# A change to a kernel

A Trainium2 kernel in Tile for eight cores. Each change is traced through the code before it is run; then its result is given, and at the end why.

## The inputs

From the reference program:

~~~python
kernel_name = 'mk_early_fusion_d1_tok_img768_r4_5a510f'
~~~

The reference program's inputs, by name, type and shape, before any split over the cores:

~~~text
x: bfloat16 [32, 3, 96, 96]
txt: bfloat16 [32, 77, 192]
L0_tok_offset_w: bfloat16 [512, 3, 16, 16]
L0_tok_offset_b: bfloat16 [512]
L0_tok_dconv_w: bfloat16 [192, 3, 16, 16]
L0_tok_bn_gamma: bfloat16 [192]
L0_tok_bn_beta: bfloat16 [192]
L0_attn_W_qkv: bfloat16 [192, 576]
L0_attn_b_qkv: bfloat16 [576]
L0_ffn_slots: bfloat16 [64, 192]
L0_ffn_scale: bfloat16 [64]
L0_ffn_fc1_weight: bfloat16 [64, 192, 768]
L0_ffn_fc1_bias: bfloat16 [64, 768]
L0_ffn_fc2_weight: bfloat16 [64, 768, 192]
L0_ffn_fc2_bias: bfloat16 [64, 192]
L0_ffn_norm_weight: bfloat16 [192]
~~~

## The kernel

This version passes the check below.

~~~python
import numpy as np
import ml_dtypes
import concourse.bass as bass
from concourse import mybir
from concourse.libnrt import PhysicalAddress
from concourse.replica_groups import get_dma_mask_from_physical, logical_to_physical_core_id
BF = mybir.dt.bfloat16
F32 = mybir.dt.float32
I32 = mybir.dt.int32
ACT = mybir.ActivationFunctionType
ALU = mybir.AluOpType
AX = mybir.AxisListType
ENG = mybir.EngineType
GROUPS = [list(range(8))]
CORES = ("core_a", "core_b", "hbm")
NB = 4
R = 2
XP = 100
TXT = 77
WP = 96
IMG = 36
T = IMG + TXT
D = 192
D1 = D + 1
EPS = 1e-5
LOGEXP = "natural_log_exp_and_others"
GELU = "gelu_and_others"
def input_shard_spec():
    return {
        "x": (CORES, None, None, None),
        "txt": (CORES, None, None),
        "L0_ffn_fc1_weight": (CORES, None, None),
        "L0_ffn_fc1_bias": (CORES, None),
        "L0_ffn_fc2_weight": (CORES, None, None),
        "L0_ffn_fc2_bias": (CORES, None),
    }
C_ID, C_SEL, C_NSEL, C_MASK, C_PERM = 0, 128, 224, 320, 320 + T
C_END = C_PERM + T + 1
def _constants():
    real = np.array([(i % 6) * 6 + i // 6 for i in range(IMG)] + list(range(IMG, T)))
    t, s = real[:, None], real[None, :]
    mask = np.where(s >= t, np.float32(0.99) ** np.maximum(s - t, 0).astype(np.float32), 0.0) / np.sqrt(np.float32(D))
    c = np.zeros((128, C_END), dtype=np.float32)
    c[:, :128] = np.eye(128)
    c[:T, C_MASK:C_MASK + T] = mask
    for b in range(NB):
        for ho in range(6):
            for q in range(4):
                c[b * 24 + ho * 4 + q, C_SEL + q * 24 + ho * 4 + b] = 1.0
    c[:, C_NSEL:C_NSEL + 96] = -c[:, C_SEL:C_SEL + 96]
    c[np.arange(T), C_PERM + real] = 1.0
    return c.astype(ml_dtypes.bfloat16)
def kernel(tc, ins, outs):
    nc = tc.nc
    V, S, P, G = nc.vector, nc.scalar, nc.tensor, nc.gpsimd
    out = outs[0]
    x, txt = ins["x"], ins["txt"]
    consts_d = nc.inline_tensor(_constants(), name="consts")
    with tc.tile_pool(name="sb", bufs=1) as sb, \
            tc.tile_pool(name="wk", bufs=4) as wk, \
            tc.tile_pool(name="ps", bufs=1, space=bass.MemoryType.PSUM) as ps, \
            tc.tile_pool(name="hbm", bufs=1, space=bass.MemoryType.DRAM) as hbm, \
            tc.manual_schedule(engines={ENG.Activation, ENG.DVE, ENG.PE, ENG.SP, ENG.Pool}):
        def bank(n=512, dt=F32, parts=128, name="t"):
            return ps.tile([parts, n], dt, name=name, tag="t", bufs=3)
        def one(tag, n=512, parts=128):
            return ps.tile([parts, n], F32, name=tag, tag=tag)
        st = sb.tile([WP, 3, 768], BF, name="st")
        V.memset(st[:, :, 0:192], 0.0)
        V.memset(st[:, 2:3, 576:768], 0.0)
        G.memset(st[:, 0:2, 576:768], 0.0)
        zt = sb.tile([128, 512], BF, name="zt")
        V.memset(zt[:], 0.0)
        cst = sb.tile([128, C_END], BF, name="cst")
        ow = sb.tile([128, 4, 768], BF, name="ow")
        owd = [ins["L0_tok_offset_w"][i * 256:(i + 1) * 256].rearrange("(q o) c h w -> o q (c h w)", q=2) for i in range(2)]
        nc.sync.dma_start(out=ow[:, 0:2, :], in_=owd[0])
        nc.scalar.dma_start(out=cst[:, 0:C_NSEL], in_=consts_d[:, 0:C_NSEL])
        ident = cst[:, 0:128]
        mask = cst[:T, C_MASK:C_MASK + T]
        sel = cst[:WP, C_SEL:C_SEL + 96]
        nsel = cst[:WP, C_NSEL:C_NSEL + 96]
        perm = cst[:T, C_PERM:C_PERM + T + 1]
        for b in range(NB):
            eng = (nc.sync, nc.scalar)[b % 2]
            p0 = b * 24
            xb = x[b].rearrange("c h w -> c (h w)")
            src = bass.AP(tensor=xb.tensor, offset=xb[0:1, 2 * 96:2 * 96 + 1].offset, ap=[[384, 22], [9216, 3], [1, 768]])
            eng.dma_start(out=st[p0 + 1:p0 + 23], in_=src)
        xe = x.rearrange("b c h w -> b c (h w)")
        G.dma_start(out=st[0:WP:24, :, 192:768], in_=xe[:, :, 0:576])
        G.dma_start(out=st[23:WP:24, :, 0:576], in_=xe[:, :, 90 * 96:96 * 96])
        nc.sync.dma_start(out=ow[:, 2:4, :], in_=owd[1])
        S.preload_act_table_set(LOGEXP)
        owT = sb.tile([97, 8, 512], BF, name="owT")
        nc.sync.dma_start(out=cst[:, C_NSEL:], in_=consts_d[:, C_NSEL:])
        nc.sync.dma_start(out=owT[96:97, 0, :], in_=ins["L0_tok_offset_b"].rearrange("(a n) -> a n", a=1))
        ofz = sb.tile([128, 4, 6, WP], BF, name="ofz")
        G.memset(ofz[:], 0.0)
        txs = sb.tile([TXT, NB, D], BF, name="txs")
        nc.sync.dma_start(out=txs[:], in_=txt.rearrange("b t d -> t b d"))
        dw = sb.tile([96, 2, 768], BF, name="dw")
        nc.sync.dma_start(out=dw[:], in_=ins["L0_tok_dconv_w"].rearrange("(h o) c y x -> o h (c y x)", h=2))
        wq = sb.tile([97, 2, 577], BF, name="wq")
        G.memset(wq[96:97, 1, :], 0.0)
        nc.sync.dma_start(out=wq[:96, :, 0:576], in_=ins["L0_attn_W_qkv"].rearrange("(h p) n -> p h n", h=2))
        nc.sync.dma_start(out=wq[96:97, 0, 0:576], in_=ins["L0_attn_b_qkv"].rearrange("(a n) -> a n", a=1))
        htok = sb.tile([T, NB, D1], BF, name="htok")
        gb = sb.tile([96, 2, 2], BF, name="gb")
        nc.sync.dma_start(out=gb[:, 0, :], in_=ins["L0_tok_bn_gamma"].rearrange("(h p) -> p h", h=2))
        nc.sync.dma_start(out=gb[:, 1, :], in_=ins["L0_tok_bn_beta"].rearrange("(h p) -> p h", h=2))
        nw = sb.tile([T, D], BF, name="nw")
        nc.sync.dma_start(out=nw[:], in_=ins["L0_ffn_norm_weight"].rearrange("(a n) -> a n", a=1).to_broadcast([T, D]))
        b2 = sb.tile([8, D], BF, name="b2")
        nc.sync.dma_start(out=b2[:], in_=ins["L0_ffn_fc2_bias"][:, :])
        w1 = sb.tile([97, 8, 2, 768], BF, name="w1")
        w2 = sb.tile([128, 8, 6, D], BF, name="w2")
        nc.sync.dma_start(out=w1[96:97, :, 0, :], in_=ins["L0_ffn_fc1_bias"].rearrange("(a s) n -> a s n", a=1))
        for s in range(8):
            nc.sync.dma_start(out=w1[:96, s], in_=ins["L0_ffn_fc1_weight"][s].rearrange("(h p) o -> p h o", h=2))
        for s in range(8):
            nc.sync.dma_start(out=w2[:, s], in_=ins["L0_ffn_fc2_weight"][s].rearrange("(j p) o -> p j o", j=6))
        epsv = sb.tile([128, 10], F32, name="epsv")
        eps_at = {}
        def const(val):
            if val not in eps_at:
                eps_at[val] = len(eps_at)
                V.memset(epsv[:, eps_at[val]:eps_at[val] + 1], val)
            return eps_at[val]
        SQ = float(np.sqrt(192.0))
        for val in (0.0, -1.0, EPS, EPS * EPS / (1 + EPS), D * EPS, float(np.log(SQ)), 1e-30, float(np.log(1e5))):
            const(val)
        def rsqrt(dst, src, eps, np_, gain=1.0):
            i, g = const(eps), const(0.0 if gain == 1.0 else float(np.log(gain)))
            S.activation(dst, src, ACT.Ln, bias=epsv[:np_, i:i + 1])
            S.activation(dst, dst, ACT.Exp, scale=-0.5, bias=epsv[:np_, g:g + 1])
        def keep_warm(n, cols=512, tag="sacc0"):
            w = one(tag) if tag else bank()
            for _ in range(n):
                P.matmul(w[:, 0:cols], zt[:, 0:128], zt[:, 0:cols], start=True, stop=True, skip_group_check=True)
        ones = sb.tile([T, 128], BF, name="ones")
        V.memset(ones[:], 1.0)
        onef = sb.tile([128, 1], F32, name="onef")
        V.memset(onef[:], 1.0)
        XD = sb.tile([WP, 8, 3, XP], BF, name="XD")
        YD = sb.tile([WP, 7, 3, XP], BF, name="YD")
        XY = sb.tile([WP, 7, 3, XP], BF, name="XY")
        for t_ in (XD, YD):
            f = t_[:].rearrange("p r c w -> p (r c) w")
            V.memset(f[:, :, 0:R], 0.0)
            V.memset(f[:, :, R + 95:XP], 0.0)
        xT = sb.tile([97, 6, 2, 4, 24], BF, name="xT")
        G.memset(xT[96:97, :, 0, 0, :], 1.0)
        slots = sb.tile([64, D], BF, name="slots")
        G.dma_start(out=slots[:], in_=ins["L0_ffn_slots"][:, :])
        sscale = sb.tile([64, 1], BF, name="sscale")
        G.dma_start(out=sscale[:], in_=ins["L0_ffn_scale"].rearrange("(s a) -> s a", a=1))
        dwr = sb.tile([96, 2, 768], BF, name="dwr")
        xh = sb.tile([97, 2, NB, T], BF, name="xh")
        G.memset(xh[96:97, 0], 1.0)
        yr = sb.tile([97, 8, 2, 8, NB], BF, name="yr")
        G.memset(yr[96:97, :, 0], 1.0)
        wT = sb.tile([96, 8, D], BF, name="wT")
        qT = sb.tile([96, 2, NB, T], BF, name="qT")
        kT = sb.tile([96, 2, NB, T], BF, name="kT")
        s1 = sb.tile([TXT, 2, NB], F32, name="s1")
        v1 = sb.tile([TXT, NB], F32, name="v1")
        g1 = sb.tile([TXT, NB], F32, name="g1")
        n1 = sb.tile([TXT, NB], F32, name="n1")
        junk = sb.tile([T, D], BF, name="junk")
        xt1 = sb.tile([TXT, NB, D], BF, name="xt1")
        ssq = sb.tile([64, 1], F32, name="ssq")
        sj = sb.tile([64, D], BF, name="sj")
        sl = sb.tile([64, D], BF, name="sl")
        slT = sb.tile([96, 2, 64], BF, name="slT")
        nm = sb.tile([TXT, NB], F32, name="nm")
        txc = sb.tile([TXT, NB, D1], BF, name="txc", tag="owr")
        wm = sb.tile([97, 2], F32, name="wm")
        b2T = sb.tile([128, 2, 8], BF, name="b2T")
        nws = sb.tile([T, D], BF, name="nws")
        def conv_weights(k4):
            pt = bank(1024, BF)
            for k in range(4):
                for h in range(2):
                    P.transpose(pt[:96, k * 192 + h * 96:k * 192 + h * 96 + 96],
                                dwr[:, h, (k4 * 4 + k) * 96:(k4 * 4 + k + 1) * 96], ident[:96, :96])
            S.copy(wT[:, k4 * 4:k4 * 4 + 4].rearrange("p k o -> p (k o)"), pt[:96, :768])
        def text_stats(b):
            S.activation(junk[:TXT], txs[:, b], ACT.Square, accum_out=s1[:, 1, b:b + 1])
            S.activation(junk[:TXT], txs[:, b], ACT.Copy, accum_out=s1[:, 0, b:b + 1])
        def text_var():
            V.tensor_scalar(nm[:], s1[:, 0], -1.0 / D, None, op0=ALU.mult)
            V.tensor_mul(v1[:], nm[:], nm[:])
            V.scalar_tensor_tensor(v1[:], s1[:, 1], 1.0 / D, v1[:], op0=ALU.mult, op1=ALU.subtract)
            V.tensor_scalar(ssq[:], ssq[:], 1e-10, None, op0=ALU.max)
        def text_rstd():
            rsqrt(g1[:], v1[:], EPS, TXT)
            rsqrt(ssq[:], ssq[:], 0.0, 64)
        def text_bias():
            V.tensor_mul(n1[:], nm[:], g1[:])
            V.tensor_mul(ssq[:], ssq[:], sscale[:])
        def text_norm():
            for b in range(NB):
                S.activation(xt1[:, b], txs[:, b], ACT.Identity, scale=g1[:, b:b + 1], bias=n1[:, b:b + 1])
            S.activation(sl[:], slots[:], ACT.Copy, scale=ssq[:])
            S.mul(nws[:], nw[:], float((1.0 + EPS) ** -0.5))
        def text_centre():
            for b in range(NB):
                S.activation(txc[:, b, 0:D], txs[:, b], ACT.Identity, bias=nm[:, b:b + 1])
            S.mul(txc[:, :, D], nm[:], -1.0)
            nc.sync.dma_start(out=htok[IMG:T], in_=txc[:])
        def centre_v():
            wv = wq[:, :, 384:576]
            V.tensor_reduce(wm[:], wv, axis=AX.X, op=ALU.add)
            V.tensor_scalar(wm[:], wm[:], 1.0 / D, None, op0=ALU.mult)
            V.tensor_sub(wv, wv, wm[:].unsqueeze(2).to_broadcast([97, 2, D]))
            V.tensor_copy(wq[:, :, 576], wm[:])
        def text_transpose():
            pt = bank(1024, BF)
            for h in range(2):
                for b in range(NB):
                    o0 = (h * NB + b) * 78
                    P.transpose(pt[:96, o0:o0 + TXT], xt1[:, b, h * 96:(h + 1) * 96], ident[:TXT, :TXT])
            pu = bank(1024, BF)
            for h in range(2):
                P.transpose(pu[:96, h * 64:h * 64 + 64], sl[:, h * 96:(h + 1) * 96], ident[:64, :64])
            P.transpose(pu[:, 128:136], b2[:, 0:128], ident[:8, :8])
            P.transpose(pu[:, 136:144], b2[:, 64:192], ident[:8, :8])
            return pt, pu
        def text_out(pt, pu):
            S.copy(xh[:96, :, :, IMG:T], pt[:96, 0:8 * 78].rearrange("p (h b t) -> p h b t", h=2, b=NB)[:, :, :, 0:TXT])
            S.copy(slT[:].rearrange("p h s -> p (h s)"), pu[:96, 0:128])
            S.copy(b2T[:].rearrange("p i s -> p (i s)"), pu[:, 128:144])
        def text_qk(which):
            dst = (qT, kT)[which]
            for h in range(2):
                pq = bank(NB * TXT, parts=96)
                for c in range(2):
                    kk = 97 - c
                    o0 = which * D + h * 96
                    P.matmul(pq[:], wq[:kk, c, o0:o0 + 96], xh[:kk, c, :, IMG:T], start=c == 0, stop=c == 1)
                (V.tensor_copy if h else S.copy)(dst[:, h, :, IMG:T], pq[:].rearrange("p (b t) -> p b t", b=NB))
        keep_warm(5, tag=None)
        owr = sb.tile([128, 4, 768], BF, name="owr", tag="owr")
        owp = {}
        def transpose_weights(o):
            V.tensor_copy(owr[:, o].rearrange("o (y c x) -> o y c x", c=3, y=16),
                          ow[:, o].rearrange("o (c y x) -> o y c x", c=3, y=16))
            owp[o] = bank(1024, BF) if o > 1 else ps.tile([128, 1024], BF, name="owp%d" % o, tag="off%d" % o)
            for k in range(8):
                P.transpose(owp[o][:96, k * 128:(k + 1) * 128], owr[:, o, k * 96:(k + 1) * 96], ident)
        def offset_weights(o):
            (V.tensor_copy if o % 2 else S.copy)(owT[:96, :, o * 128:(o + 1) * 128],
                                                 owp[o][:96, :].rearrange("p (k o) -> p k o", k=8))
        for o in range(2):
            transpose_weights(o)
        def spread(t4):
            return t4[:].rearrange("p w h (y c x) -> p (h y) c w x", y=2, c=3)
        def win(t, r0, c0):
            return t[:, r0:r0 + 4, :, c0:c0 + 96].rearrange("p y c (w x) -> p y c w x", w=6)
        sacc = [one("sacc%d" % i) for i in range(3)]
        def accumulate(pr, first, last, m):
            for wo in range(6):
                for kh in range(2):
                    slot = (wo % 2) * 2 + kh
                    P.matmul(sacc[wo // 2][:96, slot * 96:slot * 96 + 96], pr[:, wo, kh, :], m,
                             start=first and slot == 0, stop=last, skip_group_check=True)
        pr0 = sb.tile([WP, 6, 2, 96], BF, name="pr0")
        str_ = st[:].rearrange("p c (r w x) -> p r c w x", r=8, w=6)
        stv = st[:].rearrange("p c (r w) -> p c r w", r=8)
        offset_weights(0)
        G.tensor_sub(YD[:, :, :, R:R + 96].rearrange("p r c w -> p c r w"), stv[:, :, 1:8], stv[:, :, 0:7])
        for k in range(4):
            V.tensor_copy(spread(pr0)[:, k], str_[:, R + k])
        offset_weights(1)
        accumulate(pr0, True, False, sel)
        keep_warm(2, tag=None)
        for i in (1, 0, 2):
            (V.tensor_copy if i == 1 else S.copy)(
                xT[:96, 2 * i:2 * i + 2].rearrange("p a b c d -> p (a b c d)"), sacc[i][:96, 0:384])
        offp = []
        d = sb.tile([WP, 2, 384], BF, name="d")
        def offsets_out(qo, first=True, last=True):
            for wo in range(6):
                P.matmul(offp[wo // 4][:, (wo % 4) * 128:(wo % 4 + 1) * 128], ofz[:, qo, wo, :], ident,
                         start=first and qo == 0 and wo % 4 == 0, stop=last and qo == 3, skip_group_check=True)
        def offsets_in(qo):
            pt = bank(144)
            k = 0
            for q in range(4):
                for kh in range(2):
                    kk = 97 if k == 0 else 96
                    P.matmul(pt[:], owT[:kk, k, qo * 128:(qo + 1) * 128], xT[:kk, :, kh, q, :],
                             start=k == 0, stop=k == 7)
                    k += 1
            return (ofz[:, qo].rearrange("p w (b h q) -> p w h b q", b=4, h=6)[:, :, :, :, qo],
                    pt[:].rearrange("p (w h b) -> p w h b", w=6, h=6))
        taken = offsets_in(0)
        S.copy(*taken)
        transpose_weights(2)
        transpose_weights(3)
        V.tensor_sub(XD[:, :, :, R:R + 95].rearrange("p r c w -> p c r w"), stv[:, :, :, 1:96], stv[:, :, :, 0:95])
        V.tensor_copy(XD[:, :, :, R - 1:R].rearrange("p r c w -> p c r w"), stv[:, :, :, 0:1])
        V.tensor_scalar(XD[:, :, :, R + 95:R + 96].rearrange("p r c w -> p c r w"), stv[:, :, :, 95:96], -1.0, None, op0=ALU.mult)
        offset_weights(2)
        offset_weights(3)
        V.tensor_sub(XY[:, :, :, 0:XP - 1], XD[:, 1:8, :, 0:XP - 1], XD[:, 0:7, :, 0:XP - 1])
        centre_v()
        offp += [one("off0", parts=WP), one("off1", parts=WP)]
        for qo in range(4):
            if qo < 3:
                taken = offsets_in(qo + 1)
            offsets_out(qo)
            if qo < 3:
                S.copy(*taken)
        keep_warm(9, tag=None)
        text_stats(0)
        dv = d[:].rearrange("p y (k w j) -> p y k w j", k=4, w=6)
        for yx in range(2):
            S.copy(dv[:, yx, :, 0:4], offp[0][:, 0:512].rearrange("p (w k j y) -> p y k w j", w=4, k=4, j=16)[:, yx])
            V.tensor_copy(dv[:, yx, :, 4:6], offp[1][:, 0:256].rearrange("p (w k j y) -> p y k w j", w=2, k=4, j=16)[:, yx])
        rp = sb.tile([WP, 4, 2, 384], BF, name="rp")
        V.tensor_scalar(rp[:, 0], d[:], 0.0, 1.0, op0=ALU.max, op1=ALU.min)
        V.tensor_scalar(rp[:, 1], d[:], 0.0, -1.0, op0=ALU.min, op1=ALU.max)
        m1 = const(-1.0)
        S.activation(rp[:, 2], d[:], ACT.Relu, bias=epsv[:WP, m1:m1 + 1])
        S.activation(rp[:, 3], d[:], ACT.Relu, scale=-1.0, bias=epsv[:WP, m1:m1 + 1])
        far = sb.tile([WP, 2], F32, name="far")
        both = sb.tile([WP, 2, 384], BF, name="both")
        bjunk = sb.tile([WP, 2, 384], BF, name="bjunk")
        bprod = sb.tile([WP, 384], BF, name="bprod")
        def far_flags():
            S.activation(both[:], d[:], ACT.Abs)
            S.activation(both[:], both[:], ACT.Relu, bias=epsv[:WP, m1:m1 + 1])
            S.activation(bjunk[:], both[:], ACT.Relu, bias=epsv[:WP, m1:m1 + 1], accum_out=far[:, 1:2])
        def far_both():
            V.tensor_mul(bprod[:], both[:, 0], both[:, 1])
            S.activation(bjunk[:, 0], bprod[:], ACT.Copy, accum_out=far[:, 0:1])
        fs = sb.tile([1, 2], F32, name="fs")
        fi = sb.tile([1, 1], I32, name="fi")
        def far_sum():
            farp.append(bank(2, parts=1))
            P.matmul(farp[0][:], onef[:WP], far[:], start=True, stop=True)
        def far_level():
            V.tensor_scalar(fs[:], farp[0][:], 0.0, None, op0=ALU.is_gt)
            V.scalar_tensor_tensor(fi[:], fs[:, 1:2], 2.0, fs[:, 0:1], op0=ALU.mult, op1=ALU.add)
        farp = []
        def text_rest():
            for b in (1, 2, 3):
                text_stats(b)
            S.activation(sj[:], slots[:], ACT.Square, accum_out=ssq[:])
        def conv_order():
            for h in range(2):
                S.copy(dwr[:, h].rearrange("o (y c x) -> o y c x", c=3, y=16),
                              dw[:, h].rearrange("o (c y x) -> o y c x", c=3, y=16))
        gaps = {0: far_flags, 1: conv_order, 2: text_rest, 5: far_both, 6: lambda: conv_weights(0), 7: lambda: conv_weights(1),
                8: far_sum, 9: text_var, 10: text_rstd, 11: far_level, 12: lambda: (text_bias(), text_norm(), text_centre())}
        shift = [0, -1, 1, -2]
        wgt = sb.tile([WP, 4, 4, 384], BF, name="wgt")
        def cross(i, j):
            return win(XY, R + shift[i], R + shift[j]), wgt[:, i, j, :], (i == 3) != (j == 3)
        def weights(i, j0, j1):
            V.tensor_mul(wgt[:, i, j0:j1], rp[:, j0:j1, 1, :], rp[:, i, 0, :].unsqueeze(1).to_broadcast([WP, j1 - j0, 384]))
        def product(eng, term, name):
            img, w, neg = term
            pr = wk.tile([WP, 6, 2, 96], BF, name=name, bufs=2 if eng is G else 4)
            wb = w.rearrange("p (k w x) -> p k w x", k=4, w=6).unsqueeze(2).to_broadcast([WP, 4, 3, 6, 16])
            eng.tensor_mul(spread(pr), img, wb)
            return pr, nsel if neg else sel
        xs_ = [(win(XD, R, R + shift[j]), rp[:, j, 1, :], j == 3) for j in range(4)]
        ys_ = [(win(YD, R + shift[j], R), rp[:, j, 0, :], j == 3) for j in range(4)]
        on_pool = [(None, ys_[1]), (None, ys_[2]), (None, ys_[3]), (1, cross(1, 2)), (1, cross(1, 3)), (2, cross(2, 1))]
        have = {None}
        on_vec = [xs_[0], xs_[1], ys_[0], (0, 0, 4), cross(0, 0), cross(0, 1), (1, 0, 4), xs_[2], xs_[3], cross(0, 2), cross(0, 3),
                  (2, 0, 2), cross(1, 0), cross(1, 1), (3, 0, 2), cross(2, 0), cross(3, 0), cross(3, 1)]
        tv, tp, n = 0.0, 0.0, 0
        pooled = []
        def feed_pool(count):
            nonlocal tp
            for _ in range(count):
                tp += 2.45
                pooled.append((tp, product(G, on_pool.pop(0)[1], "prp")))
        def drain_pool(now):
            while pooled and pooled[0][0] <= now:
                pr, m = pooled.pop(0)[1]
                accumulate(pr, False, False, m)
        feed_pool(2)
        for item in on_vec:
            if len(item) == 3 and isinstance(item[0], int):
                weights(*item)
                have.add(item[0])
                tv += 0.9
                continue
            tv += 0.68
            pr, m = product(V, item, "pr")
            drain_pool(tv)
            accumulate(pr, False, False, m)
            if on_pool and len(pooled) < 2 and on_pool[0][0] in have:
                feed_pool(1)
            if n in gaps:
                gaps[n]()
            n += 1
        assert not on_pool
        drain_pool(1e9)
        def far_samples():
            fb = sb.tile([WP, 6144], F32, name="fb", tag="og")
            d32, cur, hat = (fb[:, i * 768:(i + 1) * 768].rearrange("p (y n) -> p y n", y=2) for i in range(3))
            acc, tmp = (fb[:, 2304 + i * 1152:3456 + i * 1152].rearrange("p (w h n) -> p w h n", w=6, h=2) for i in range(2))
            for half in range(2):
                for qo in range(4):
                    oz, op_ = offsets_in(qo)
                    if half:
                        V.tensor_sub(oz, op_, oz)
                    else:
                        V.tensor_copy(oz, op_)
                for qo in range(4):
                    offsets_out(qo, half == 0, half == 1)
            d3 = d32.rearrange("p y (k w j) -> p y k w j", k=4, w=6)
            for yx in range(2):
                V.tensor_copy(d3[:, yx, :, 0:4], offp[0][:, 0:512].rearrange("p (w k j y) -> p y k w j", w=4, k=4, j=16)[:, yx])
                V.tensor_copy(d3[:, yx, :, 4:6], offp[1][:, 0:256].rearrange("p (w k j y) -> p y k w j", w=2, k=4, j=16)[:, yx])
            V.tensor_scalar(d32, d32, 97.0, -97.0, op0=ALU.min, op1=ALU.max)
            top = sb.tile([WP, 1], F32, name="top")
            topb = sb.tile([WP, 1], BF, name="topb")
            V.tensor_reduce(top[:], d32.rearrange("p y n -> p (y n)"), axis=AX.X, op=ALU.max, apply_absolute_value=True)
            V.tensor_copy(topb[:], top[:])
            pt = bank(WP, parts=1)
            P.matmul(pt[:], topb[:], ident[:WP, :WP], start=True, stop=True)
            mf = sb.tile([1, 1], F32, name="mf")
            mi = sb.tile([1, 1], I32, name="mi")
            mb_ = sb.tile([1, 1], BF, name="mb_")
            ms = sb.tile([WP, 1], F32, name="ms")
            V.tensor_reduce(mf[:], pt[:], axis=AX.X, op=ALU.max)
            V.tensor_scalar(mf[:], mf[:], 2.5, 97.0, op0=ALU.add, op1=ALU.min)
            V.tensor_copy(mi[:], mf[:])
            V.tensor_copy(mb_[:], mi[:])
            pt = bank(1, parts=WP)
            P.matmul(pt[:], ones[0:1, :WP], mb_[:], start=True, stop=True)
            V.tensor_copy(ms[:], pt[:])
            reach = nc.values_load(mi[0:1, 0:1], min_val=0, max_val=97)
            FP, PW = 97, 290
            FN = 112640
            xpad = hbm.tile([12, FN], BF, name="xpad")
            xi = xpad[:, FP * PW:FP * PW + 96 * PW].rearrange("c (h w) -> c h w", w=PW)[:, :, FP:FP + 96]
            wide = xpad[:].rearrange("c n -> (c n)").rearrange("(p n) -> p n", p=128)
            for n0 in range(0, 10560, 512):
                n1_ = min(10560, n0 + 512)
                nc.sync.dma_start(out=wide[:, n0:n1_], in_=zt[:, 0:n1_ - n0])
            nc.sync.dma_start(out=xi, in_=x.rearrange("b c h w -> (b c) h w"))
            wn = wgt[:].rearrange("p i j n -> p (i j n)")
            V.memset(wn, 0.0)
            V.memset(acc, 0.0)
            V.tensor_scalar(cur[:, 0], d32[:, 0], ms[:], None, op0=ALU.add)
            span = reach * 2 + 1
            with tc.For_i(0, span, 1) as i:
                V.scalar_tensor_tensor(hat[:, 0], cur[:, 0], -1.0, cur[:, 0], op0=ALU.mult, op1=ALU.max)
                V.tensor_scalar(hat[:, 0], hat[:, 0], -1.0, 1.0, op0=ALU.mult, op1=ALU.add)
                V.tensor_scalar(cur[:, 0], cur[:, 0], -1.0, None, op0=ALU.add)
                V.tensor_scalar(cur[:, 1], d32[:, 1], ms[:], None, op0=ALU.add)
                with tc.For_i(0, span, 1) as j:
                    at = (i + FP - reach) * PW + (j + FP - reach)
                    for b in range(NB):
                        nc.sync.dma_start(
                            out=wn[b * 24:b * 24 + 24, 0:3480].rearrange("p (c f) -> p c f", c=3),
                            in_=xpad[b * 3:b * 3 + 3, bass.ds(at, 96 * PW)].rearrange("c (p f) -> p c f", p=24))
                    V.scalar_tensor_tensor(hat[:, 1], cur[:, 1], -1.0, cur[:, 1], op0=ALU.mult, op1=ALU.max)
                    V.tensor_scalar(hat[:, 1], hat[:, 1], -1.0, 1.0, op0=ALU.mult, op1=ALU.add)
                    V.tensor_scalar(cur[:, 1], cur[:, 1], -1.0, None, op0=ALU.add)
                    V.tensor_scalar(hat[:, 1], hat[:, 1], 0.0, None, op0=ALU.max)
                    V.scalar_tensor_tensor(hat[:, 1], hat[:, 0], 0.0, hat[:, 1], op0=ALU.max, op1=ALU.mult)
                    V.tensor_mul(tmp.rearrange("p w h (y c x) -> p (h y) c w x", y=2, c=3),
                                 wn[:, 0:3480].rearrange("p (c r w) -> p r c w", c=3, r=4)[:, :, :, 0:96].rearrange(
                                     "p r c (w x) -> p r c w x", w=6),
                                 hat[:, 1].rearrange("p (k w x) -> p k w x", k=4, w=6).unsqueeze(2).to_broadcast([WP, 4, 3, 6, 16]))
                    V.tensor_add(acc, acc, tmp)
            pr = wk.tile([WP, 6, 2, 96], BF, name="pr")
            V.tensor_copy(pr[:], acc)
            accumulate(pr, True, True, sel)
        level = nc.values_load(fi[0:1, 0:1], min_val=0, max_val=3)
        with tc.If(level > 0):
            for i in (2, 3):
                weights(i, 2, 4)
            for i in (2, 3):
                for j in (2, 3):
                    corner = i == 2 and j == 2
                    pr, m = product(G if corner else V, cross(i, j), "prp" if corner else "pr")
                    if corner:
                        late = pr, m
                    else:
                        accumulate(pr, False, False, m)
            accumulate(late[0], False, True, late[1])
            with tc.If(level > 1):
                far_samples()
        sT = sb.tile([96, 6, 2, 4, 24], BF, name="sT")
        for i in range(3):
            (V.tensor_copy if i == 1 else S.copy)(
                sT[:, 2 * i:2 * i + 2].rearrange("p a b c d -> p (a b c d)"), sacc[i][:96, 0:384])
        text = text_transpose()
        keep_warm(2, tag="off0")
        text_out(*text)
        yp = [one("off1", 144, 96), one("sacc1", 144, 96)]
        for h in range(2):
            for k in range(8):
                P.matmul(yp[h][:], wT[:, k, h * 96:(h + 1) * 96], sT[:, :, k % 2, k // 2, :], start=k == 0, stop=k == 7)
        bst = sb.tile([96, 12], F32, name="bst")
        bsr = sb.tile([96, 8, 12], F32, name="bsr")
        for h in range(2):
            V.bn_stats(bst[:, h * 6:(h + 1) * 6], yp[h][:])
        for which in range(2):
            text_qk(which)
        keep_warm(10, tag="sacc0")
        with tc.collective(replica_groups=GROUPS, shared_outs=[bsr[:]], sems=1) as cc:
            inc = cc.remote_dma_broadcast_einops(bsr[:], bst[:], remote_sem=cc.sems[0], repeat="R p f -> S p R f")
            cc.wait_inc(cc.sems[0], inc, acquire=[bsr[:]])
        T1 = T + 1
        U = T1 // 2
        og = sb.tile([U, NB, 8, 2 * D], BF, name="og", tag="og")
        G.memset(og[:], 0.0)
        mv = sb.tile([96, 2, 2], F32, name="mv")
        for h in range(2):
            V.bn_aggr(mv[:, h], bsr[:, :, h * 6:(h + 1) * 6])
        bsc = sb.tile([96, 2], F32, name="bsc")
        bbi = sb.tile([96, 2], F32, name="bbi")
        rsqrt(bsc[:], mv[:, :, 1], EPS, 96)
        S.preload_act_table_set(GELU)
        V.tensor_mul(bsc[:], bsc[:], gb[:, 0, :])
        V.tensor_mul(bbi[:], mv[:, :, 0], bsc[:])
        V.tensor_sub(bbi[:], gb[:, 1, :], bbi[:])
        hT = sb.tile([96, 2, NB, IMG], BF, name="hT")
        for h in range(2):
            S.activation(hT[:, h].rearrange("p b i -> p i b"), yp[h][:].rearrange("p (i b) -> p i b", b=NB),
                         ACT.Gelu, bias=bbi[:, h:h + 1], scale=bsc[:, h:h + 1])
        S.preload_act_table_set(LOGEXP)
        NI = NB * IMG
        sm = bank(NI, parts=96)
        for h in range(2):
            P.matmul(sm[:], ones[:96, :96], hT[:, h], start=h == 0, stop=h == 1)
        keep_warm(3, tag="sacc1")
        xc = sb.tile([96, 2, NI], BF, name="xc")
        sq = sb.tile([96, 2, NI], BF, name="sq")
        for h in range(2):
            V.scalar_tensor_tensor(xc[:, h], sm[:], -1.0 / D, hT[:, h].rearrange("p b t -> p (b t)"), op0=ALU.mult, op1=ALU.add)
        V.tensor_mul(sq[:], xc[:], xc[:])
        vr = bank(NI, parts=96)
        for h in range(2):
            P.matmul(vr[:], ones[:96, :96], sq[:, h], start=h == 0, stop=h == 1)
        pm = bank(NB, parts=IMG)
        for b in range(NB):
            for h in range(2):
                P.matmul(pm[:, b:b + 1], hT[:, h, b, :], ones[:96, 0:1], start=h == 0, stop=h == 1)
        pt = bank(1024, BF)
        for b in range(NB):
            for h in range(2):
                P.transpose(pt[:IMG, b * D + h * 96:b * D + h * 96 + 96], xc[:, h, b * IMG:(b + 1) * IMG], ident[:96, :96])
        keep_warm(2, tag="sacc1")
        rs = sb.tile([96, NI], F32, name="rs")
        rsqrt(rs[:], vr[:], D * EPS, 96, SQ)
        S.copy(htok[0:IMG, :, 0:D], pt[:IMG, 0:NB * D].rearrange("p (b d) -> p b d", b=NB))
        S.mul(htok[0:IMG, :, D], pm[:], 1.0 / D)
        for h in range(2):
            V.tensor_mul(xh[:96, h, :, 0:IMG], xc[:, h].rearrange("p (b t) -> p b t", b=NB),
                         rs[:].rearrange("p (b t) -> p b t", b=NB))
        for which, dst in ((0, qT), (1, kT)):
            pq = bank(2 * NI, parts=96)
            for h in range(2):
                for c in range(2):
                    kk = 97 - c
                    o0 = which * D + h * 96
                    P.matmul(pq[:, h * NI:(h + 1) * NI], wq[:kk, c, o0:o0 + 96], xh[:kk, c, :, 0:IMG], start=c == 0, stop=c == 1)
            (S.copy if which else V.tensor_copy)(dst[:, :, :, 0:IMG], pq[:].rearrange("p (h b t) -> p h b t", h=2, b=NB))
        pairs = ((0, 1), (2, 3))
        v = sb.tile([T, NB, D1], BF, name="v")
        pp = sb.tile([T, NB, T], BF, name="pp")
        for pr2, bs in enumerate(pairs):
            pv = one("sacc%d" % (1 + pr2), 2 * D1, T)
            for i, b in enumerate(bs):
                for c in range(2):
                    kk = 97 - c
                    P.matmul(pv[:, i * D1:(i + 1) * D1], xh[:kk, c, b, :], wq[:kk, c, 384:577], start=c == 0, stop=c == 1)
            scp = bank(2 * T, parts=T)
            for i, b in enumerate(bs):
                for c in range(2):
                    P.matmul(scp[:, i * T:(i + 1) * T], kT[:, c, b, :], qT[:, c, b, :], start=c == 0, stop=c == 1)
            S.copy(v[:, bs[0]:bs[0] + 2].rearrange("p b d -> p (b d)"), pv[:])
            V.tensor_mul(pp[:, bs[0]:bs[0] + 2], scp[:].rearrange("p (b s) -> p b s", b=2),
                         mask.unsqueeze(1).to_broadcast([T, 2, T]))
        h2p = [one("off0", parts=T), one("off1", parts=T)]
        for pr2, bs in enumerate(pairs):
            for i, b in enumerate(bs):
                o = h2p[pr2][:, i * D1:(i + 1) * D1]
                P.matmul(o, ident[:T, :T], htok[:, b, :], start=True, stop=False)
                P.matmul(o, pp[:, b, :], v[:, b, :], start=False, stop=True)
        keep_warm(8, tag="sacc1")
        h2 = sb.tile([T, NB, D], BF, name="h2")
        hm = sb.tile([T, NB], F32, name="hm")
        vs = sb.tile([T, NB], F32, name="vs")
        gbig = sb.tile([T, NB], F32, name="gbig")
        un = sb.tile([T, NB, D], BF, name="un")
        xn = sb.tile([T, NB, D], BF, name="xn")
        ju = sb.tile([T, D], BF, name="ju")
        nrm = sb.tile([T, NB], F32, name="nrm")
        dgt = sb.tile([T, NB, T], BF, name="dgt")
        tokT = sb.tile([96, 2, NB, T], BF, name="tokT")
        def hc(pr2):
            return h2p[pr2][:, 0:2 * D1].rearrange("p (b d) -> p b d", b=2)
        for pr2, bs in enumerate(pairs):
            V.tensor_mul(un[:, bs[0]:bs[0] + 2], hc(pr2)[:, :, 0:D], nws[:].unsqueeze(1).to_broadcast([T, 2, D]))
            for i, b in enumerate(bs):
                S.activation(junk[:], hc(pr2)[:, i, 0:D], ACT.Square, accum_out=vs[:, b:b + 1])
        for b in range(NB):
            V.scalar_tensor_tensor(ju[:], un[:, b], 1.0, un[:, b], op0=ALU.mult, op1=ALU.mult, accum_out=nrm[:, b:b + 1])
        i0, i1 = const(EPS * EPS / (1 + EPS)), const(float(np.log(1e5)))
        S.activation(vs[:], vs[:], ACT.Ln, scale=1.0 / D, bias=epsv[:T, i0:i0 + 1])
        S.activation(gbig[:], vs[:], ACT.Exp, scale=-0.5, bias=epsv[:T, i1:i1 + 1])
        rsqrt(nrm[:], nrm[:], 1e-30, T)
        tkp = []
        for pr2, bs in enumerate(pairs):
            tkp.append(bank(4 * T, parts=96))
            for i, b in enumerate(bs):
                V.tensor_scalar(dgt[:, b], ident[:T, :T], nrm[:, b:b + 1], gbig[:, b:b + 1], op0=ALU.mult, op1=ALU.min)
                for h in range(2):
                    o0 = (h * 2 + i) * T
                    P.matmul(tkp[pr2][:, o0:o0 + T], un[:, b, h * 96:(h + 1) * 96], dgt[:, b], start=True, stop=True)
            (V.tensor_copy if pr2 else S.copy)(tokT[:, :, bs[0]:bs[0] + 2, :],
                                               tkp[pr2][:].rearrange("p (h b t) -> p h b t", h=2, b=2))
        lst = [bank(2 * T, parts=64) for _ in range(2)]
        lts = [one("sacc0", 256, T), one("sacc2", 256, T)]
        dm = sb.tile([64, NB], F32, name="dm")
        dg = sb.tile([64, NB, 64], BF, name="dg")
        for pr2, bs in enumerate(pairs):
            bb = slice(bs[0], bs[0] + 2)
            for c in range(2):
                P.matmul(lst[pr2][:], slT[:, c, :], tokT[:, c, bb, :], start=c == 0, stop=c == 1)
            V.tensor_reduce(dm[:, bb], lst[pr2][:].rearrange("p (b t) -> p b t", b=2), axis=AX.X, op=ALU.max, negate=True)
        for b in range(NB):
            for c in range(2):
                P.matmul(lts[0][:, b * 64:(b + 1) * 64], tokT[:, c, b, :], slT[:, c, :], start=b == 0 and c == 0, stop=False,
                         skip_group_check=True)
        for bs in pairs:
            bb = slice(bs[0], bs[0] + 2)
            V.tensor_mul(dg[:, bb], ident[:64, :64].unsqueeze(1).to_broadcast([64, 2, 64]),
                         dm[:, bb].unsqueeze(2).to_broadcast([64, 2, 64]))
            for b in bs:
                P.matmul(lts[0][:, b * 64:(b + 1) * 64], ones[:64, :T], dg[:, b, :], start=False, stop=b == NB - 1,
                         skip_group_check=True)
        for b in range(NB):
            V.tensor_scalar(xn[:, b], un[:, b], gbig[:, b:b + 1], 1e-5, op0=ALU.mult, op1=ALU.mult)
        for b in range(NB):
            for c in range(2):
                P.matmul(lts[1][:, b * 64:(b + 1) * 64], tokT[:, c, b, :], slT[:, c, :], start=c == 0, stop=c == 1)
        de = sb.tile([T, NB, 64], BF, name="de")
        S.activation(de[:].rearrange("p b s -> p (b s)"), lts[0][:], ACT.Exp)
        dsp = bank(256, parts=96)
        P.matmul(dsp[:], ones[:T, :96], de[:].rearrange("p b s -> p (b s)"), start=True, stop=True)
        yps = bank(512, parts=96)
        for h in range(2):
            for b in range(NB):
                o0 = (h * NB + b) * 64
                P.matmul(yps[:, o0:o0 + 64], xn[:, b, h * 96:(h + 1) * 96], de[:, b, :], start=True, stop=True)
        dsr = sb.tile([96, 256], F32, name="dsr")
        S.activation(dsr[:], dsp[:], ACT.Ln)
        S.activation(dsr[:], dsr[:], ACT.Exp, scale=-1.0)
        keep_warm(10, tag="sacc0")
        cm = sb.tile([T, NB], F32, name="cm")
        V.tensor_reduce(cm[:], lts[1][:].rearrange("p (b s) -> p b s", b=NB), axis=AX.X, op=ALU.max, negate=True)
        ys = sb.tile([96, 8, 2, 8, NB], BF, name="ys")
        for h in range(2):
            V.tensor_mul(ys[:, :, h].rearrange("p S s b -> p b S s"),
                         yps[:, h * 256:(h + 1) * 256].rearrange("p (b S s) -> p b S s", b=NB, S=8),
                         dsr[:].rearrange("p (b S s) -> p b S s", b=NB, S=8))
        with tc.collective(replica_groups=GROUPS, shared_outs=[yr[:]], sems=1) as cc:
            inc = cc.remote_dma_broadcast_einops(
                yr[:96].rearrange("p R h s b -> p R (h s b)"), ys[:].rearrange("p S h s b -> p S (h s b)"),
                remote_sem=cc.sems[0], rearrange="R p S f -> S p R f")
            cc.wait_inc(cc.sems[0], inc, acquire=[yr[:]])
        ce = sb.tile([T, NB, 64], BF, name="ce")
        cs = sb.tile([T, NB], F32, name="cs")
        cn = sb.tile([T, NB, 64], BF, name="cn")
        for b in range(NB):
            S.activation(ce[:, b], lts[1][:, b * 64:(b + 1) * 64], ACT.Exp, bias=cm[:, b:b + 1], accum_out=cs[:, b:b + 1])
        S.preload_act_table_set(GELU)
        V.reciprocal(cs[:], cs[:])
        V.tensor_mul(cn[:], ce[:], cs[:].unsqueeze(2).to_broadcast([T, NB, 64]))
        cT = sb.tile([64, NB, T1], BF, name="cT")
        pt = bank(512, parts=64)
        for b in range(NB):
            P.matmul(pt[:, b * T1:(b + 1) * T1], cn[:, b], perm, start=True, stop=True)
        V.tensor_copy(cT[:].rearrange("p b t -> p (b t)"), pt[:, 0:NB * T1])
        for i in range(2):
            V.tensor_copy(hm[:, 2 * i:2 * i + 2], hc(i)[:, :, D])
            V.tensor_tensor(h2[:, 2 * i:2 * i + 2], hc(i)[:, :, 0:D], hm[:, 2 * i:2 * i + 2].unsqueeze(2).to_broadcast([T, 2, D]),
                            op=ALU.add)
        hg = sb.tile([128, 8, 6, 32], BF, name="hg", tag="owr")
        for sp in range(4):
            f1 = bank()
            for si in range(2):
                s = 2 * sp + si
                for j in range(6):
                    o0 = si * 192 + j * 32
                    for c in range(2):
                        kk = 97 - c
                        P.matmul(f1[:, o0:o0 + 32], w1[:kk, s, c, j * 128:(j + 1) * 128],
                                 yr[:kk, :, c, s, :], start=c == 0, stop=c == 1)
            S.activation(hg[:, 2 * sp:2 * sp + 2].rearrange("p s j b -> p (s j b)"), f1[:, 0:384], ACT.Gelu)
        cuts = ((0, 0, 128), (64, 64, 64))
        y2s = [sb.tile([128, 8, 8, NB], BF, name="y2s%d" % i) for i in range(2)]
        y2r = [sb.tile([128, 8, 8, NB], BF, name="y2r%d" % i) for i in range(2)]
        y2c = sb.tile([64, NB, D], BF, name="y2c")
        with tc.collective(replica_groups=GROUPS, shared_outs=[y2r[0][:], y2r[1][64:128]], sems=2) as cc:
            for i, (d0, p0, n) in enumerate(cuts):
                y2p = bank(256)
                for s in range(8):
                    for j in range(6):
                        P.matmul(y2p[:, s * 32:(s + 1) * 32], w2[:, s, j, d0:d0 + 128], hg[:, s, j, :],
                                 start=j == 0, stop=j == 5)
                V.tensor_add(y2s[i][p0:].rearrange("p S s b -> p s S b"),
                             y2p[p0:].rearrange("p (s S b) -> p s S b", s=8, S=8),
                             b2T[p0:, i].unsqueeze(2).unsqueeze(3).to_broadcast([n, 8, 8, NB]))
                inc = cc.remote_dma_broadcast_einops(
                    y2r[i][p0:].rearrange("p R s b -> p R (s b)"), y2s[i][p0:].rearrange("p S s b -> p S (s b)"),
                    remote_sem=cc.sems[i], rearrange="R p S f -> S p R f")
            fos = [one(t_, parts=U) for t_ in ("sacc0", "sacc1", "sacc2", "off0")]
            for b in range(NB):
                for k in range(2):
                    P.matmul(fos[b][:, k * D:(k + 1) * D], perm[:, k:T1:2], h2[:, b, :], start=k == 0, stop=False,
                             skip_group_check=True)
            for i in range(2):
                cc.wait_inc(cc.sems[i], inc, acquire=[y2r[i][cuts[i][1]:]])
        for i, (d0, p0, n) in enumerate(cuts):
            pt = bank(512, BF, parts=64)
            for b in range(NB):
                P.transpose(pt[:, b * n:(b + 1) * n], y2r[i][p0:, :, :, b].rearrange("p R s -> p (R s)"), ident[p0:, p0:])
            (S.copy if i else V.tensor_copy)(y2c[:, :, i * 128:i * 128 + n], pt[:, 0:NB * n].rearrange("p (b d) -> p b d", b=NB))
        ot = sb.tile([U, NB, 2, D], BF, name="ot")
        def to_root(arm, r):
            base = arm.logical - arm.logical % 8
            root = logical_to_physical_core_id(base, arm.node_id_4)
            return root, get_dma_mask_from_physical(logical_to_physical_core_id(base + r, arm.node_id_4), root)
        with tc.collective(replica_groups=GROUPS, shared_outs=[og[:]], sems=NB) as cc:
            for b in range(NB):
                fo = fos[b]
                for k in range(2):
                    P.matmul(fo[:, k * D:(k + 1) * D], cT[:, b, k:T1:2], y2c[:, b], start=False, stop=k == 1,
                             skip_group_check=True)
                (V.tensor_copy if b % 2 else S.copy)(ot[:, b].rearrange("p k d -> p (k d)"), fo[:, 0:2 * D])
            for arm in tc.SwitchCoreId([ENG.Pool]):
                rank = arm.logical % 8
                if rank:
                    root, mask_ = to_root(arm, rank)
                    pa = PhysicalAddress.from_phys(root, node_id=arm.node_id_4)
                    for i in range(NB):
                        cc.remote_dma(og[:, i, rank], ot[:, i].rearrange("p k d -> p (k d)"), remote_sem=cc.sems[i], pid=pa.pnc, routing_id=pa.rid, dma_engine_mask=mask_)
                else:
                    cc.wait_entry_barrier(synchronizes=[og[:]])
                    total = sum(to_root(arm, r)[1].bit_count() for r in range(1, 8))
                    for i in range(NB):
                        cc.wait_inc(cc.sems[i], total, acquire=[og[:, i]])
        ow_ = out[:, :, :].tensor
        for b in range(NB):
            eng = (nc.sync, nc.scalar)[b % 2]
            eng.dma_start(out=bass.AP(tensor=ow_, offset=b * T * D, ap=[[2 * D, U - 1], [1, 2 * D]]),
                          in_=ot[0:U - 1, b].rearrange("p k d -> p (k d)"))
        nc.sync.dma_start(out=out[0:NB, T - 1:T, :].rearrange("b t d -> t b d"), in_=ot[U - 1:U, :, 0, :])
        for b in range(NB):
            src = bass.AP(tensor=ow_, offset=(NB + b) * T * D, ap=[[2 * D, U - 1], [NB * T * D, 7], [1, 2 * D]])
            (nc.sync, nc.scalar)[b % 2].dma_start(out=src, in_=og[0:U - 1, b, 1:8, :])
        for b in range(NB):
            (nc.sync, nc.scalar)[b % 2].dma_start(out=out.rearrange("(r b) t d -> b t r d", r=8)[b, T - 1:T, 1:8, :],
                                                  in_=og[U - 1:U, b, 1:8, 0:D])
~~~

## The check

Each version is built for the chip and then run in the instruction-level simulator with its race detector on. The run must end, and the outputs must be finite and agree with the reference within bounds. A version can fail by a data race, a semaphore race, a deadlock, NaN or inf, wrong values, a read of memory that it has not written, or a refusal by the build. The simulator fills memory that was never written with NaN and refuses most reads of bytes that still belong to an earlier tile. Tile gives a tile its slot at its first write; tiles of one tag take their slots in the order in which the code first writes them, while other ready work may be reordered; a deadlock over slots is found when the kernel is built. The race detector takes semaphore waits and drains, with what follows from them, as order. Queue order serves between TensorE's matmuls and transposes, except in the row-tile case below; on another engine it does not order a compute instruction's write after an earlier compute instruction's read, whatever the distance. It also counts as data races, when nothing orders them, two engines on one PSUM bank and 32-partition quadrant, reads included; two matmuls from different row tiles of one tiling mode into one bank and quadrant; and two Pool instructions in which different Q7 cores both read or both write the same 16 partitions, the cores being counted from each operand's start partition. A wait on an engine's compute instruction covers its earlier compute instructions. Most reads of SBUF or PSUM bytes last written under another tensor's name are refused, padding included.

## Change 1, to the kernel above

~~~diff
--- before.py
+++ after.py
@@ -239,7 +239,7 @@
                     kk = 97 - c
                     o0 = which * D + h * 96
                     P.matmul(pq[:], wq[:kk, c, o0:o0 + 96], xh[:kk, c, :, IMG:T], start=c == 0, stop=c == 1)
-                (V.tensor_copy if h else S.copy)(dst[:, h, :, IMG:T], pq[:].rearrange("p (b t) -> p b t", b=NB))
+                S.copy(dst[:, h, :, IMG:T], pq[:].rearrange("p (b t) -> p b t", b=NB))
         keep_warm(5, tag=None)
         owr = sb.tile([128, 4, 768], BF, name="owr", tag="owr")
         owp = {}
@@ -354,7 +354,7 @@
                 S.copy(dwr[:, h].rearrange("o (y c x) -> o y c x", c=3, y=16),
                               dw[:, h].rearrange("o (c y x) -> o y c x", c=3, y=16))
         gaps = {0: far_flags, 1: conv_order, 2: text_rest, 5: far_both, 6: lambda: conv_weights(0), 7: lambda: conv_weights(1),
-                8: far_sum, 9: text_var, 10: text_rstd, 11: far_level, 12: lambda: (text_bias(), text_norm(), text_centre())}
+                8: lambda: (far_sum(), text_var(), text_rstd()), 10: lambda: (far_level(), text_bias(), text_norm())}
         shift = [0, -1, 1, -2]
         wgt = sb.tile([WP, 4, 4, 384], BF, name="wgt")
         def cross(i, j):
@@ -476,6 +476,8 @@
             pr = wk.tile([WP, 6, 2, 96], BF, name="pr")
             V.tensor_copy(pr[:], acc)
             accumulate(pr, True, True, sel)
+        text_out(*text_transpose())
+        text_centre()
         level = nc.values_load(fi[0:1, 0:1], min_val=0, max_val=3)
         with tc.If(level > 0):
             for i in (2, 3):
@@ -495,9 +497,6 @@
         for i in range(3):
             (V.tensor_copy if i == 1 else S.copy)(
                 sT[:, 2 * i:2 * i + 2].rearrange("p a b c d -> p (a b c d)"), sacc[i][:96, 0:384])
-        text = text_transpose()
-        keep_warm(2, tag="off0")
-        text_out(*text)
         yp = [one("off1", 144, 96), one("sacc1", 144, 96)]
         for h in range(2):
             for k in range(8):
@@ -514,7 +513,7 @@
             cc.wait_inc(cc.sems[0], inc, acquire=[bsr[:]])
         T1 = T + 1
         U = T1 // 2
-        og = sb.tile([U, NB, 8, 2 * D], BF, name="og", tag="og")
+        og = sb.tile([U, 8, NB, 2 * D], BF, name="og", tag="og")
         G.memset(og[:], 0.0)
         mv = sb.tile([96, 2, 2], F32, name="mv")
         for h in range(2):
@@ -603,21 +602,30 @@
         tokT = sb.tile([96, 2, NB, T], BF, name="tokT")
         def hc(pr2):
             return h2p[pr2][:, 0:2 * D1].rearrange("p (b d) -> p b d", b=2)
+        def var_sum(b):
+            S.activation(junk[:], hc(b // 2)[:, b % 2, 0:D], ACT.Square, accum_out=vs[:, b:b + 1])
         for pr2, bs in enumerate(pairs):
             V.tensor_mul(un[:, bs[0]:bs[0] + 2], hc(pr2)[:, :, 0:D], nws[:].unsqueeze(1).to_broadcast([T, 2, D]))
-            for i, b in enumerate(bs):
-                S.activation(junk[:], hc(pr2)[:, i, 0:D], ACT.Square, accum_out=vs[:, b:b + 1])
-        for b in range(NB):
+        for b in (2, 3):
             V.scalar_tensor_tensor(ju[:], un[:, b], 1.0, un[:, b], op0=ALU.mult, op1=ALU.mult, accum_out=nrm[:, b:b + 1])
+        var_sum(0)
+        for b in (0, 1):
+            S.activation(junk[:], un[:, b], ACT.Square, accum_out=nrm[:, b:b + 1])
+        for b in (1, 2, 3):
+            var_sum(b)
         i0, i1 = const(EPS * EPS / (1 + EPS)), const(float(np.log(1e5)))
+        rsqrt(nrm[:], nrm[:], 1e-30, T)
         S.activation(vs[:], vs[:], ACT.Ln, scale=1.0 / D, bias=epsv[:T, i0:i0 + 1])
         S.activation(gbig[:], vs[:], ACT.Exp, scale=-0.5, bias=epsv[:T, i1:i1 + 1])
-        rsqrt(nrm[:], nrm[:], 1e-30, T)
+        V.tensor_tensor(nrm[:], nrm[:], gbig[:], op=ALU.min)
         tkp = []
         for pr2, bs in enumerate(pairs):
             tkp.append(bank(4 * T, parts=96))
             for i, b in enumerate(bs):
-                V.tensor_scalar(dgt[:, b], ident[:T, :T], nrm[:, b:b + 1], gbig[:, b:b + 1], op0=ALU.mult, op1=ALU.min)
+                if i:
+                    S.activation(dgt[:, b], ident[:T, :T], ACT.Copy, scale=nrm[:, b:b + 1])
+                else:
+                    V.tensor_scalar(dgt[:, b], ident[:T, :T], nrm[:, b:b + 1], None, op0=ALU.mult)
                 for h in range(2):
                     o0 = (h * 2 + i) * T
                     P.matmul(tkp[pr2][:, o0:o0 + T], un[:, b, h * 96:(h + 1) * 96], dgt[:, b], start=True, stop=True)
@@ -660,7 +668,7 @@
         dsr = sb.tile([96, 256], F32, name="dsr")
         S.activation(dsr[:], dsp[:], ACT.Ln)
         S.activation(dsr[:], dsr[:], ACT.Exp, scale=-1.0)
-        keep_warm(10, tag="sacc0")
+        keep_warm(7, tag="sacc0")
         cm = sb.tile([T, NB], F32, name="cm")
         V.tensor_reduce(cm[:], lts[1][:].rearrange("p (b s) -> p b s", b=NB), axis=AX.X, op=ALU.max, negate=True)
         ys = sb.tile([96, 8, 2, 8, NB], BF, name="ys")
@@ -749,12 +757,12 @@
                     root, mask_ = to_root(arm, rank)
                     pa = PhysicalAddress.from_phys(root, node_id=arm.node_id_4)
                     for i in range(NB):
-                        cc.remote_dma(og[:, i, rank], ot[:, i].rearrange("p k d -> p (k d)"), remote_sem=cc.sems[i], pid=pa.pnc, routing_id=pa.rid, dma_engine_mask=mask_)
+                        cc.remote_dma(og[:, rank, i], ot[:, i].rearrange("p k d -> p (k d)"), remote_sem=cc.sems[i], pid=pa.pnc, routing_id=pa.rid, dma_engine_mask=mask_)
                 else:
                     cc.wait_entry_barrier(synchronizes=[og[:]])
                     total = sum(to_root(arm, r)[1].bit_count() for r in range(1, 8))
                     for i in range(NB):
-                        cc.wait_inc(cc.sems[i], total, acquire=[og[:, i]])
+                        cc.wait_inc(cc.sems[i], total, acquire=[og[:, 1:8, i]])
         ow_ = out[:, :, :].tensor
         for b in range(NB):
             eng = (nc.sync, nc.scalar)[b % 2]
@@ -763,7 +771,6 @@
         nc.sync.dma_start(out=out[0:NB, T - 1:T, :].rearrange("b t d -> t b d"), in_=ot[U - 1:U, :, 0, :])
         for b in range(NB):
             src = bass.AP(tensor=ow_, offset=(NB + b) * T * D, ap=[[2 * D, U - 1], [NB * T * D, 7], [1, 2 * D]])
-            (nc.sync, nc.scalar)[b % 2].dma_start(out=src, in_=og[0:U - 1, b, 1:8, :])
-        for b in range(NB):
-            (nc.sync, nc.scalar)[b % 2].dma_start(out=out.rearrange("(r b) t d -> b t r d", r=8)[b, T - 1:T, 1:8, :],
-                                                  in_=og[U - 1:U, b, 1:8, 0:D])
+            (nc.sync, nc.scalar)[b % 2].dma_start(out=src, in_=og[0:U - 1, 1:8, b, :])
+        nc.sync.dma_start(out=out[NB:, T - 1:T, :].rearrange("b t d -> t b d"),
+                          in_=og[U - 1:U, 1:8, :, 0:D].rearrange("p r b d -> p (r b) d"))
~~~

### Trace

1. The diff in order.
- `text_qk`: both PSUM copies are now on ScalarE.
- `gaps`: `text_var` and `text_rstd` join `far_sum` at 8. `far_level`, `text_bias` and `text_norm` sit at 10, and `text_centre` leaves the table.
- `text_out(*text_transpose())` and `text_centre()` go ahead of the `level` load. The old text block goes, along with a warm-up on tag `off0`.
- `og` is reordered to `[U, 8, NB, 2*D]`, with its remote writes, acquires and reads re-indexed. The last four small DMAs become one.
- `nrm` and `vs` sums are split between ScalarE and VectorE. The min moves onto `nrm`, and `dgt` for `i == 1` moves to ScalarE.
- One warm-up drops from 10 to 7 matmuls on `sacc0`.

2. `text_qk`. `S.copy(dst[:, h, :, IMG:T], pq...)` reads 308 fp32 of one bank and writes bf16 SBUF, which is legal for ScalarE. The four `pq` tiles use tag `t` with three slots. The fourth needs the first one's copy, which is ScalarE's earliest of the four and needs only its matmuls. No cycle arises.

3. Does every gap key still fire? `on_vec` has 18 entries, of which four are weights, so `n` runs 0 to 13. Index 8 is `cross(0, 3)` and index 10 is `cross(1, 1)`. Both are reached, after 0, 1, 2, 5, 6 and 7.

4. Producers at gap 8. `far_sum` reads `far`, whose two columns come from gaps 0 and 5. `text_var` reads `s1`: column b=0 comes from `text_stats(0)` before the loop, and 1, 2, 3 from `text_rest` at gap 2, which also writes `ssq`. `text_rstd` reads `v1` and `ssq`, both finished in `text_var`. Its constants EPS and 0.0 are already in `eps_at`.

At gap 10, `far_level` reads `farp[0]`, appended at 8. `text_bias` needs `nm`, `g1`, `ssq` and `sscale`; `text_norm` needs `g1`, `n1` and `ssq`. All are written earlier.

5. Could the two in-order queues block each other here? VectorE at gap 8 waits for ScalarE's `text_rest`. ScalarE before that point waits only on `d`, `dw` and `txs`. ScalarE's `far_both` waits on `bprod`, VectorE work of gap 5. The copies of `conv_weights` wait on TensorE transposes of `dwr`, written by ScalarE at gap 1. Then `text_rstd` waits for `text_var`, and `text_bias` for `text_rstd`. Every wait points backward in program order, so the chain ends.

6. Slots of tag `t` around the move. The sequence is `conv_weights(0)`, `conv_weights(1)`, `farp[0]`, then text `pt` and `pu`. `pt` takes the first slot, freed by the gap 6 copy, and `pu` the second, freed by the gap 7 copy. `accumulate` uses only `sacc`. `text_out` reads both before the `If`, so `far_samples` starts with nothing of these pending.

7. Text data at the new position. Transposes read `xt1` and `sl`, written by `text_norm` at gap 10; `b2` comes from its DMA. `text_out` fills `xh[:96, :, :, IMG:T]`, `slT` and `b2T`. The ones row `xh[96:97, 0]` is an early Pool memset on another partition. The first reader of this `xh` part is `text_qk`, still later.

8. `text_centre` now writes `txc` after the product loop. Tag `owr` has one slot and three tiles: `owr`, `txc`, `hg`. First writes remain in that order: `owr` in `transpose_weights(0)`, `txc` here, `hg` after the second collective. `owr`'s last readers are the transposes for o=3, long done. `txc`'s reader is the DMA into `htok[IMG:T]`, also before the `If`. `htok` is read by `h2p` much later.

9. The vanished warm-up on `off0`. Tag order was `owp0`, `offp[0]`, warm-up, `h2p[0]`, `fos[3]`; it is now without the third. `h2p[0]` waits for the readers of `offp[0]`, including those inside the `If`. Does anything read columns the warm-up filled? `hc(0)` reads columns 0 to 385. The matmuls with `start=True` write 0:193 and 193:386 on 113 partitions, so no stale byte is read. The second start clears flags of the first region, but that b's two matmuls are finished by then, since the loop completes each b.

10. `og` size: 8·4·384·2 = 24576 bytes as before, equal to `fb` at 6144·4 under tag `og`. A write `og[:, rank, i]` is 57 partitions by 384 contiguous elements, matching `ot[:, i]`. For rank 1, i=0 the offset is 1536 elements; for rank 4, i=2 it is 6912; for rank 7, i=3 it is 11904, ending at 12288. None overlap.

11. Do the acquires cover the reads? `total` counts all seven senders on `cc.sems[i]`, and `acquire=[og[:, 1:8, i]]` names exactly those seven blocks. The dropped rank-0 blocks receive no remote write and only the memset. Output DMAs read `og[0:U-1, 1:8, b, :]`, shape [56, 7, 384], matching `src`. Each b is covered by its own acquire. How the builder tracks a strided acquire is not printed; its region as written covers the region read.

12. The joined last DMA. `p r b d -> p (r b) d`: r steps 1536 and b steps 384, with 4·384 = 1536, so the dims merge to 28 steps of 384. The destination `out[NB:, T-1:T, :]` becomes [1, 28, 192], batch 4 + (r-1)·4 + b = 4r + b, as in the old `(r b)` order. The row is the last token, from `k=0` of partition 56, as before. This DMA depends on all four acquires, each of which precedes it.

13. Statistics after `h2p`. VectorE writes `un` for both pairs, then `nrm[:, 2]` and `nrm[:, 3]`. ScalarE does `var_sum(0)`, then `nrm[:, 0]` and `nrm[:, 1]` from `un`, then `vs` columns 1, 2, 3. All four columns of each are written before `rsqrt`. ScalarE and VectorE both read `h2p` banks: VectorE for `un`, ScalarE in `var_sum`. Is that an unordered collision? The PSUM page of the Trainium skill makes read against read on one bank and quadrant an error, but these are managed tiles with generated same-bank waits, so the pair is ordered. Repeated writes to `junk` are on one tile and tracked.

14. Algebra of the min. Before, `dgt = min(ident*nrm, gbig)`: the diagonal is min(nrm, gbig), off it min(0, gbig) = 0 because `gbig` is an exponential, hence positive. Now `nrm` is minimised with `gbig` and then scaled by `ident`, giving the same values. Operands are fp32 [113, 4] in SBUF at partition 0.

15. `S.activation(dgt[:, b], ident, ACT.Copy, scale=nrm[:, b:b+1])`: the ScalarE page of the Trainium skill allows a per-partition pointer scale, and the form matches `sl`. Queue order: ScalarE writes dgt 1, copies `tokT` for pair 0, writes dgt 3. TensorE's pair-0 matmuls need dgt 0 and 1 only. No cycle.

16. `keep_warm(7, tag="sacc0")` only shortens; its tile waits for the Exp reader of `lts[0]`, and nothing reads its data.

17. Weighing: no step left an unwritten read, altered value or wait cycle. The riskiest new access is the joined read of `og[U-1:U, 1:8, :, 0:D]`, closed by `acquire=[og[:, 1:8, i]]` over all four i. The remaining doubt is the builder's treatment of that strided acquire. The forecast is a pass.

Verdict before the run: it passes the check (chance of passing: 85 in 100).

### Result

The version passed the check.

## Why change 1 passed

A near version deadlocked:

~~~text
concourse.bass_interp.DeadlockException: Deadlock detected!
Tile t_828 (needed by I-767, BassTileConditionalBlock from kernel.py::481) is waiting for a slot of tag 't' (without tag= or offset=, a tile's tag is its name) of pool 'ps' (bufs=3); only 2 of that tag's slots are held (by t_739, t_748), but this control-flow block can't start until as many are free as its body uses.
If the tiles on a line above must be live at the same time, raise bufs= for their tag or give some of them another tag.
Core 0, ins I-1112, InstTensorCopy from kernel.py::497 deadlocked waiting for instruction I-816, InstMatmult from kernel.py::266 to complete in instruction I-1112
[cut]
~~~

From that version to this one (the hunks that bear on the fault; 4 others are left out):

~~~diff
--- before.py
+++ after.py
@@ -477,5 +477,6 @@
             V.tensor_copy(pr[:], acc)
             accumulate(pr, True, True, sel)
-        text = text_transpose()
+        text_out(*text_transpose())
+        text_centre()
         level = nc.values_load(fi[0:1, 0:1], min_val=0, max_val=3)
         with tc.If(level > 0):
@@ -497,5 +498,4 @@
             (V.tensor_copy if i == 1 else S.copy)(
                 sT[:, 2 * i:2 * i + 2].rearrange("p a b c d -> p (a b c d)"), sacc[i][:96, 0:384])
-        text_out(*text)
         yp = [one("off1", 144, 96), one("sacc1", 144, 96)]
         for h in range(2):
~~~

The easiest place to break was the pair of PSUM tiles `pt` and `pu` that `text_transpose` takes from tag `t`, which has `bufs=3`. The block `with tc.If(level > 0)` contains `far_samples`, whose `offsets_in` and `bank` calls take slots of the same tag. The message states the deciding rule: a control-flow block cannot start until as many slots are free as its body uses.

The near version wrote `text = text_transpose()` before the `level` load and left `text_out(*text)` after the block. Its message says two slots are held, by `t_739` and `t_748`, and that the block, which needs `t_828`, cannot start until as many are free as its body uses; with `bufs=3` the one slot left was too few. The holders are likely `pt` and `pu`, since only `text_out` reads those, so their release stood behind the block that waited for it. The line about `I-1112` and `I-816` is likely a consequence: an `sT` copy behind the block.

This version writes `text_out(*text_transpose())` ahead of the block, so both tiles are read and freed first. `far_level` at gap 10 likewise frees `farp[0]`. In the kernel before the change both calls stood after the block, so nothing was held across it. Tile found the deadlock while building, so no program reached a chip.

The trace in hindsight. The forecast was right. Step 6 decided it: "`text_out` reads both before the `If`, so `far_samples` starts with nothing of these pending." It did not state the message's rule that the block needs its slots free at the start, and step 17 named the joined `og` read as riskiest instead.

Step 5 is false in "ScalarE before that point waits only on `d`, `dw` and `txs`": `text_rest` also reads `slots`, loaded by its own DMA. The conclusion stands, as that DMA depends on no later work. Step 1 is false in that the `vs` sums are split between ScalarE and VectorE: only the `nrm` sums are, and all four `vs` sums stay on ScalarE, as step 13 has it.

The result settles, for the simulator, the doubt of steps 11 and 17 about the strided `acquire=[og[:, 1:8, i]]`; a chip run of it was not run. Step 11 rightly said that the builder's tracking is not printed.

To carry over. When work that fills PSUM tiles of a shared tag moves ahead of a `tc.If` whose body uses that tag, check that every reader of those tiles moves ahead too, so the slots are free when the block must start.
